# A change to a kernel

A Trainium2 kernel in Tile for eight cores. Each change is traced through the code before it is run; then its result is given, and at the end why.

## The inputs

From the reference program:

~~~python
kernel_name = 'mk_decoder_preln_d1_seqx_r8_586054'
~~~

The reference program's inputs, by name, type and shape, before any split over the cores:

~~~text
x: bfloat16 [1, 1024, 128]
ctx_1024: bfloat16 [1, 6404, 128]
L0_attn_W_dq: bfloat16 [128, 32]
L0_attn_W_uq: bfloat16 [32, 128]
L0_attn_W_dkv: bfloat16 [128, 32]
L0_attn_W_uk: bfloat16 [32, 128]
L0_attn_W_uv: bfloat16 [32, 128]
L0_attn_W_o: bfloat16 [128, 128]
L0_xattn_Wq: bfloat16 [128, 16, 8]
L0_xattn_Wk: bfloat16 [128, 16, 8]
L0_xattn_Wv: bfloat16 [128, 16, 8]
L0_xattn_Wo: bfloat16 [16, 8, 128]
L0_ffn_w_gate: bfloat16 [384, 128]
L0_ffn_w_up: bfloat16 [384, 128]
L0_ffn_w_down: bfloat16 [128, 384]
~~~

## The kernel

This version passes the check below. Parts that the changes do not touch are left out, as marked.

~~~python
import math
import ml_dtypes
import numpy as np
import concourse.bass as bass
from concourse import mybir
F32 = mybir.dt.float32
BF16 = mybir.dt.bfloat16
ALU = mybir.AluOpType
ACTF = mybir.ActivationFunctionType
AX = mybir.AxisListType
NEG = -1.0e30
MAGIC = 1.5 * 2.0**23
def input_shard_spec():
    return {}
def _const_tables():
    p = np.arange(128)
    ident = np.eye(128, dtype=np.float32)
    cent = np.eye(128, dtype=np.float32) - 1.0 / 128.0
    delta32 = np.zeros((128, 2, 4, 16), np.float32)
    e16 = np.zeros((128, 4, 16), np.float32)
    for r in range(128):
        delta32[r, (r % 32) // 16, :, r % 16] = 1.0
# ... lines 23 to 29 left out
    for r in range(128):
        for g in range(8):
            if r // 32 == g // 2 and r % 32 < 4:
                vsel[r, g] = 1.0
    tab = np.concatenate(
# ... lines 35 to 37 left out
    for c in range(8):
        i32 = (p % 32)[:, None]
        core[c, :, :256] = np.where(np.arange(256)[None, :] > 8 * i32 + c, NEG, 0.0)
        core[c, :, 256:] = np.where(
            (np.arange(128)[None, :] > 8 * i32 + c) & (i32 < 16), NEG, 0.0
        )
    f32 = np.concatenate([ident, bd, bd * (8.0 ** -0.5)], axis=1).astype(np.float32)
    return tab.astype(ml_dtypes.bfloat16), core.astype(ml_dtypes.bfloat16), f32
def kernel(tc, ins, outs):
    nc = tc.nc
    V, A, T, G = nc.vector, nc.scalar, nc.tensor, nc.gpsimd
# ... lines 49 to 57 left out
    PAD = {mybir.EngineType.PE, mybir.EngineType.Activation, mybir.EngineType.DVE}
    groups = [list(range(8))]
    PC = 3 * 128 + 3 * 8 * 17
    def sync_after(inst, target):
        tc.add_manual_dep(
            inst.ins,
            target.ins.name,
            mybir.DependencyInfo(mybir.DependencyClass.Sync, mybir.DependencyReason.DATA),
            reason="pair the row tiles",
        )
    with contextlib.ExitStack() as es:
# ... lines 69 to 75 left out
        def ps2(dtype=F32, n=1024):
            return sp.tile([128, n], dtype, tag="S", name="S")
        def pm(dtype=F32, n=512):
            return mp.tile([128, n], dtype, tag="M", name="M")
        xr = x.rearrange("(j p) d -> p j d", p=128)
        xt = cp.tile([128, 8, 128], BF16, name="xt")
        nc.sync.dma_start(out=xt[:, 0:4, :], in_=xr[:, 0:4, :])
        xm = cp.tile([128, 128], BF16, name="xm")
# ... lines 84 to 87 left out
        tab = cp.tile([128, tab_np.shape[1]], BF16, name="tab")
        nc.scalar.dma_start(out=tab[:, 0:256], in_=tab_d[:, 0:256])
        wd = cp.tile([128, 64], BF16, name="wd")
        nc.scalar.dma_start(out=wd[:, 0:32], in_=ins["L0_attn_W_dq"][:, :])
        nc.scalar.dma_start(out=wd[:, 32:64], in_=ins["L0_attn_W_dkv"][:, :])
        wu = cp.tile([64, 3, 128], BF16, name="wu")
        for k, nm in enumerate(("L0_attn_W_uq", "L0_attn_W_uk", "L0_attn_W_uv")):
            G.dma_start(
                out=wu[:, k, :], in_=ins[nm][:, :].unsqueeze(0).broadcast_to([2, 32, 128])
            )
        ctx_o = cp.tile([128, 8, 128], BF16, name="ctx_o")
# ... lines 99 to 102 left out
        wk = cp.tile([128, 128], BF16, name="wk")
        wv = cp.tile([128, 128], BF16, name="wv")
# ... lines 105 to 108 left out
        cm = cp.tile([128, 384], BF16, name="cm")
# ... lines 110 to 114 left out
        cf = cp.tile([128, f32_np.shape[1]], F32, name="cf")
        nc.sync.dma_start(out=cf[:], in_=f32_d[:])
        wq = cp.tile([128, 128], BF16, name="wq")
        wo_s = cp.tile([128, 128], BF16, name="wo_s")
        wo_x = cp.tile([128, 128], BF16, name="wo_x")
        ctx_l = cp.tile([4, 128], BF16, name="ctx_l")
# ... lines 121 to 124 left out
        wg = cp.tile([128, 3, 128], BF16, name="wg")
        nc.sync.dma_start(out=wg[:], in_=ins["L0_ffn_w_gate"].rearrange("(t p) d -> p t d", p=128))
        wup = cp.tile([128, 3, 128], BF16, name="wup")
        nc.sync.dma_start(out=wup[:], in_=ins["L0_ffn_w_up"].rearrange("(t p) d -> p t d", p=128))
        wdn = cp.tile([128, 384], BF16, name="wdn")
# ... lines 130 to 139 left out
        oall = mp.tile([128, 512], F32, tag="O", name="oall")
        wuq4 = cp.tile([64, 4, 4, 4, 8], BF16, name="wuq4")
        L = cp.tile([128, 4, 128], BF16, name="L")
        aT_s = cp.tile([128, 128], BF16, name="aT_s")
        aT_x = cp.tile([128, 128], BF16, name="aT_x")
        wq4 = cp.tile([128, 4, 4, 4, 8], BF16, name="wq4")
        v_self = cp.tile([128, 8, 8, 32], BF16, name="v_self")
        kv_o = cp.tile([128, 2, PC], BF16, name="kv_o")
        kv_c = cp.tile([128, 2 * 128 + 2 * 8 * 17], BF16, name="kv_c")
        kv_all = [cp.tile([128, 8, PC], BF16, name=f"kv_all{k}") for k in range(2)]
        slots = [cp.tile([1, 8, k], F32, name=f"slot{n}") for n, k in enumerate((1, 2, 1, 1))]
        every = cp.tile([128, 8, 128], BF16, name="every")
        ones1 = cp.tile([1, 128], F32, name="ones1")
        inv1 = cp.tile([1, 128], F32, name="inv1")
        floors = cp.tile([1, 4], F32, name="floors")
        zeros = cp.tile([128, 256], BF16, name="zeros")
        warm = cp.tile([128, 1], F32, name="warm")
        pars = [cp.tile([128, k], F32, name=f"par{n}") for n, k in enumerate((1, 2, 1, 1))]
        v_l = cp.tile([128, 8, 32], BF16, name="v_l")
        k_l = cp.tile([128, 32], BF16, name="k_l")
        cl = cp.tile([128, 4, 32], BF16, name="cl")
        qx = cp.tile([128, 2, 256], BF16, name="qx")
        qa = cp.tile([128, 512], BF16, name="qa")
        kmx = cp.tile([128, 6], BF16, name="kmx")
        kmb = cp.tile([128, 4], BF16, name="kmb")
        bnd = cp.tile([128, 2], F32, name="bnd")
        q_st = cp.tile([128, 256], BF16, name="q_st")
        m_st = cp.tile([128, 256], BF16, name="m_st")
        kv_st = cp.tile([128, 2, 384], BF16, name="kv_st")
        k_sts = cp.tile([128, 6, 128], BF16, name="k_sts")
        v_sts = cp.tile([128, 6, 136], BF16, name="v_sts")
        k_st = cp.tile([128, 128], BF16, name="k_st")
        v_st = cp.tile([128, 136], BF16, name="v_st")
        mxp = cp.tile([128, 4, 18], F32, name="mxp")
        mxx = cp.tile([128, 4], F32, name="mxx")
        unsafe = cp.tile([1, 1], mybir.dt.int32, name="unsafe")
# ... lines 176 to 206 left out
        def busy(o_, n, start=False, early=False):
            for _ in range(n):
                T.matmul(
                    out=o_[:, 0:256],
                    lhsT=zeros[:, 0:128],
                    rhs=zeros[:] if early else kh[:, 0:256],
                    start=start,
                    stop=start,
                    skip_group_check=True,
                )
        lnb = cp.tile([128, 2], F32, name="lnb")
        V.memset(lnb[:, 0:1], 1e-5)
        V.memset(lnb[:, 1:2], math.log(8.0**-0.5))
        def ln_stats(tiles, name, scaled=False, between=None):
            n = len(tiles)
            st = wp.tile([128, n, 6], F32, name=name + "_st")
            mv = wp.tile([128, n, 2], F32, name=name + "_mv")
            for k, t_ in enumerate(tiles):
                if k == 4 and between:
                    between()
                V.bn_stats(out=st[:, k, :], in_=t_)
            for k in range(n):
                V.bn_aggr(out=mv[:, k, :], in_=st[:, k, :])
            return mv, ln_rstd(mv, n, name, scaled)
        def ln_rstd(mv, n, name, scaled):
            r = wp.tile([128, n], F32, name=name + "_r")
            l = wp.tile([128, n], F32, name=name + "_l")
            A.activation(out=l[:], in_=mv[:, :, 1], func=ACTF.Ln, bias=lnb[:, 0:1])
            m = n - 1 if scaled else n
            A.activation(out=r[:, 0:m], in_=l[:, 0:m], func=ACTF.Exp, scale=-0.5)
            if scaled:
                A.activation(out=r[:, m:n], in_=l[:, m:n], func=ACTF.Exp, scale=-0.5, bias=lnb[:, 1:2])
            return r
        xT = wp.tile([128, 9, 128], BF16, name="xT")
        cs = wp.tile([128, 9, 32], F32, name="cs")
        cb = wp.tile([128, 9, 64], BF16, name="cb")
        cT = wp.tile([64, 9, 128], BF16, name="cT")
        kh = wp.tile([128, 1024], BF16, name="kh")
        kl = wp.tile([128, 1024], BF16, name="kl")
        qh = wp.tile([128, 512], BF16, name="qh")
        ql = wp.tile([128, 512], BF16, name="ql")
        wc = wp.tile([128, 2, 64], BF16, name="wc")
        SL = ((0, 5), (5, 9))
        SRC = (
# ... lines 251 to 253 left out
        rst = {}
        def q_stats(half, between=None):
            rst[half] = ln_stats(SRC[half], f"ln1{half}", half == 0, between)[1]
        def q_xT(half):
# ... lines 258 to 269 left out
        def q_c(half):
            s0, s1 = SL[half]
            pc = ps2() if half == 0 else oall
            for k in range(s1 - s0):
                wsl = slice(0, 32) if s0 + k == 4 else slice(32, 64)
                o_ = pc[:, 32 * k : 32 * k + 32]
                T.matmul(out=o_, lhsT=xT[:, s0 + k, :], rhs=wc[:, 0, wsl], start=True, stop=False)
                T.matmul(out=o_, lhsT=xT[:, s0 + k, :], rhs=wc[:, 1, wsl], start=False, stop=True)
            return pc
        def q_cs(half, pc):
            s0, s1 = SL[half]
            n = s1 - s0
            if half == 1:
                ev = wp.tile([128, 128], F32, name="cev")
# ... lines 284 to 297 left out
        def q_cT(half):
            s0, s1 = SL[half]
            n = s1 - s0
            pt = ps2(BF16, 2048) if half == 0 else pm(BF16, 1024)
            for k in range(n):
                T.transpose(out=pt[0:64, 128 * k : 128 * k + 128], in_=cb[:, s0 + k, :], identity=ident)
            (A.copy if half == 0 else V.tensor_copy)(out=cT[:, s0:s1, :].rearrange("p j t -> p (j t)"), in_=pt[0:64, 0 : 128 * n])
        def q_kq(half, pk=None):
            t0 = 0 if half == 0 else 5
            pk = pk or ps2()
            pq = pm() if half == 0 else pk[:, 512:1024]
            for r in range(4):
                T.matmul(
# ... lines 311 to 324 left out
        def q_kq_copy(half, pq, pk):
            ks = slice(512 * half, 512 * half + 512)
            qs = slice(256 * half, 256 * half + 256)
            A.copy(out=kh[:, ks], in_=pk[:, 0:512])
            V.tensor_copy(out=qh[:, qs], in_=pq[:, 0:256])
            V.tensor_tensor(out=ql[:, qs], in0=pq[:, 0:256], in1=qh[:, qs], op=ALU.subtract)
            V.tensor_tensor(out=kl[:, ks], in0=pk[:, 0:512], in1=kh[:, ks], op=ALU.subtract)
        def q_v(half):
            t0 = 0 if half == 0 else 5
            pv = oall if half == 0 else pm()
            for k in range(4):
                T.matmul(
                    out=pv[:, 128 * k : 128 * k + 128], lhsT=cT[:, t0 + k, :], rhs=wu[:, 2, :], start=True, stop=True
                )
            return pv
        def q_vcopy(half, pv, copy=A.copy):
            copy(
                out=v_self[:, 4 * half : 4 * half + 4, :, 0:16],
                in_=pv[:, 0:512].rearrange("p (j g k) -> p j g k", j=4, g=8),
            )
        mx = wp.tile([128, 2, 4, 4], F32, name="mx")
        mrow = wp.tile([128, 512], BF16, name="mrow")
        deferred = []
        def max_gen(a, u, hps=(0, 1), split=False):
            nk = 256 * (a + 1)
            k0 = 512 * u
            kn = min(512, nk - k0)
            band = k0 + kn == nk
            pss = {hp: ps2() for hp in hps if not (split and hp)}
            single = (oall, pm()) if split else None
            hgs = [hg for hg in range(4) if hg // 2 in hps]
            qc = slice(128 * a, 128 * a + 128)
            def view(t):
                return t[:].rearrange("p (b k) -> p b k", b=2)[:, :, 0:kn]
            def reduce(hp, src=None):
                if split and hp:
                    for k in range(2):
                        V.tensor_reduce(
                            out=mx[:, u, a, 2 + k : 3 + k], in_=single[k][:, 0:kn], axis=AX.X, op=ALU.max
                        )
                    return None
                return V.tensor_reduce(
                    out=mx[:, u, a, 2 * hp : 2 * hp + 2], in_=view(src or pss[hp]), axis=AX.X, op=ALU.max
                )
            def evacuate(hp):
                t = wp.tile([128, 1024], F32, name=f"mxs{a}{u}{hp}")
                A.copy(out=view(t), in_=view(pss[hp]))
                deferred.append(lambda: reduce(hp, t))
            for step in range(4 if band else 3):
                for hg in hgs:
                    rows = slice(32 * hg, 32 * hg + 32)
                    c0 = 0 if split and hg > 1 else 512 * (hg % 2)
                    ps = single[hg - 2] if split and hg > 1 else pss[hg // 2]
                    if step < 3:
                        T.matmul(
# ... lines 380 to 382 left out
                            start=step == 0,
                            stop=step == 2 and not band,
                        )
                    else:
                        T.matmul(
                            out=ps[:, c0 + kn - 256 : c0 + kn],
# ... lines 389 to 395 left out
        def max_mm(a, u, hps=(0, 1), split=False):
            for r in max_gen(a, u, hps, split):
                pass
            return r[0]
        def max_row(half):
            hs = slice(2 * half, 2 * half + 2)
            if half == 1:
                V.tensor_tensor(out=mx[:, 0, hs, :], in0=mx[:, 0, hs, :], in1=mx[:, 1, hs, :], op=ALU.max)
            V.tensor_scalar(
                out=L[:].rearrange("p a (h k) -> p a h k", k=32)[:, hs, :, 0],
                in0=mx[:, 0, hs, :],
                scalar1=-1.0,
                scalar2=None,
                op0=ALU.mult,
            )
            yield
            pmr = pm()
            for k in range(2):
                a = 2 * half + k
                T.matmul(out=pmr[:, 128 * k : 128 * k + 128], lhsT=L[:, a, :], rhs=ident, start=True, stop=True)
            V.tensor_copy(out=mrow[:, 256 * half : 256 * half + 256], in_=pmr[:, 0:256])
        def sa_geom(half, jp):
            js = (2 * jp, 2 * jp + 1)
            c0 = [max(64 * j, 256 * half) for j in js]
            w = [256 * (half + 1) - c for c in c0]
            return js, c0, w, (0, w[0])
        def sa_s(half, jp, steps, pss):
            js, c0, w, off = sa_geom(half, jp)
            for step in steps:
                for n, j in enumerate(js):
                    diag = 64 * j >= 256 * half
                    kc = slice(128 * j, 128 * j + 128)
                    qc = slice(c0[n], c0[n] + w[n])
                    if step == 4 and not diag:
                        continue
                    for hg in range(4):
                        rows = slice(32 * hg, 32 * hg + 32)
                        b0 = 512 * (hg % 2) + off[n]
                        ps = pss[hg // 2]
                        if step < 4:
                            T.matmul(
                                out=ps[:, b0 : b0 + w[n]],
                                lhsT=(kh[rows, kc], kl[rows, kc], kh[rows, kc], ones_row[rows, :])[step],
                                rhs=(qh, qh, ql, mrow)[step][rows, qc],
                                start=step == 0 and n == 0,
                                stop=step == 3,
                                skip_group_check=True,
                            )
                        else:
                            T.matmul(
                                out=ps[:, b0 : b0 + 64],
                                lhsT=negt[rows, :],
                                rhs=e16[rows, :],
# ... lines 449 to 453 left out
        def sa_e(half, jp, pss):
            _, _, w, _ = sa_geom(half, jp)
            pts, acts = [], []
            for hp in range(2):
                pt_ = pp.tile([128, 2, 512], BF16, tag="P", name="P")
# ... lines 459 to 467 left out
        UNITS = ((0,), (1,), (2,), (3,), (4,), (5,), (6, 7))
        def unit_geom(n):
            js = UNITS[n]
            c0 = [max(64 * j, 256) for j in js]
            w = [512 - c for c in c0]
            return js, c0, w, [sum(w[:k]) for k in range(len(js))]
        def unit_s(n):
            js, c0, w, off = unit_geom(n)
            ps = ps2()
            for hp in range(2):
                if hp == 1:
                    T.drain()
                for k, j in enumerate(js):
                    kc = slice(128 * j, 128 * j + 128)
                    qc = slice(c0[k], c0[k] + w[k])
                    diag = j >= 4
                    for step in range(5 if diag else 4):
                        for b in range(2):
                            hg = 2 * hp + b
                            rows = slice(32 * hg, 32 * hg + 32)
                            b0 = 512 * b + 256 * hp + off[k]
                            if step < 4:
                                T.matmul(
                                    out=ps[:, b0 : b0 + w[k]],
                                    lhsT=(kh[rows, kc], kl[rows, kc], kh[rows, kc], ones_row[rows, :])[step],
                                    rhs=(qh, qh, ql, mrow)[step][rows, qc],
                                    start=step == 0 and k == 0 and hp == 0,
                                    stop=step == 3 and not diag,
                                    skip_group_check=True,
                                )
                            else:
                                T.matmul(
                                    out=ps[:, b0 : b0 + 64],
                                    lhsT=negt[rows, :],
                                    rhs=e16[rows, :],
                                    start=False,
                                    stop=True,
                                    skip_group_check=True,
                                )
            return [ps]
        def unit_e(n, pss):
            _, _, w, _ = unit_geom(n)
            pt_ = pp.tile([128, 2, 512], BF16, tag="P", name="P")
            act = A.activation(
                out=pt_[:].rearrange("p b (h k) -> p b h k", h=2)[:, :, :, 0 : sum(w)],
                in_=pss[0][:].rearrange("p (b h k) -> p b h k", b=2, h=2)[:, :, :, 0 : sum(w)],
                func=ACTF.Exp,
            )
            return [pt_], [act]
        def unit_pv(n, pt_):
            js, c0, w, off = unit_geom(n)
            for k, j in enumerate(js):
                for g in range(8):
                    hp, ct = g // 4, g % 4
# ... lines 522 to 534 left out
        def sa_pv(half, jp, pts, hp, start):
            js, c0, w, off = sa_geom(half, jp)
            for n, j in enumerate(js):
                for ct in range(4):
                    g = 4 * hp + ct
                    b, e = ct // 2, ct % 2
                    o0 = 128 * hp + (c0[n] - 256 * half) // 2
                    T.matmul(
# ... lines 543 to 546 left out
                        ],
                        start=(start and n == 0 and hp == 0),
                        stop=False,
                        skip_group_check=True,
                    )
        def attn_t(o_ap, aT, half, name, blocked, copy=None):
            copy = copy or V.tensor_copy
            osb = wp.tile([128, 256], BF16, name=name + "_osb")
            if blocked:
                for h in range(2):
# ... lines 557 to 559 left out
                    )
            else:
                copy(out=osb[:], in_=o_ap)
            yield
# ... lines 564 to 567 left out
            rden = wp.tile([64, 2, 2, 4], F32, name=name + "_rden")
            V.reciprocal(out=rden[:], in_=tv[:, :, :, :, 16])
            av = wp.tile([64, 2, 4, 2, 8], BF16, name=name + "_av")
# ... lines 571 to 582 left out
        def attn_out(aT, wo, resid, name):
            if name == "xa":
                with tc.If(flag[0] > 0):
                    cross_guarded()
            po = pm()
            T.matmul(out=po[:, 0:128], lhsT=aT[:], rhs=wo, start=True, stop=True)
            xo = wp.tile([128, 128], F32, name=name + "_x")
            V.tensor_tensor(out=xo[:], in0=po[:, 0:128], in1=resid, op=ALU.add)
            return xo
        def cross_q(x1, half):
            st2 = wp.tile([128, 6], F32, name=f"ln2{half}_st")
            mv2 = wp.tile([128, 1, 2], F32, name=f"ln2{half}_mv")
# ... lines 595 to 598 left out
            xn2 = wp.tile([128, 128], BF16, name=f"xn2{half}")
# ... lines 600 to 605 left out
            xn2T = wp.tile([128, 64], BF16, name=f"xn2T{half}")
# ... lines 607 to 617 left out
            if half == 0:
                A.activation(out=qx[:, half, :], in_=pq[:, 0:256], func=ACTF.Copy, scale=8.0**-0.5)
            else:
                V.tensor_scalar(
                    out=qx[:, half, :], in0=pq[:, 0:256], scalar1=8.0**-0.5, scalar2=None, op0=ALU.mult
                )
        x1s = []
        def sa_finish(half):
            yield from attn_t(oall[:, 0:256], aT_s, half, f"sa{half}", True, A.copy if half == 0 else None)
            x1s.append(attn_out(aT_s, wo_s[:], xm[:], f"sa{half}"))
            yield from cross_q(x1s[-1], half)
        ctx_t = tp2.tile([128, 1024], BF16, tag="ctxT", name="ctxT")
        def prep_t():
            t1 = pm(BF16, 1024)
            for k in range(8):
                T.transpose(out=t1[:, 128 * k : 128 * k + 128], in_=ctx_o[:, k, :], identity=ident)
            for k in range(2):
                A.copy(out=ctx_t[:, 512 * k : 512 * k + 512], in_=t1[:, 512 * k : 512 * k + 512])
        def prep_k(u, copy=A.copy):
            t2 = pm()
            T.matmul(
                out=t2[:, 0:384], lhsT=wk[:], rhs=ctx_t[:, 384 * u : 384 * u + 384], start=True, stop=True
            )
            copy(out=kv_o[:, u, 0:384], in_=t2[:, 0:384])
        def prep_v(u, copy=A.copy):
            t3 = pm()
            for k in range(3):
                c = 3 * u + k
                T.matmul(
                    out=t3[:, 128 * k : 128 * k + 128],
                    lhsT=ctx_t[:, 128 * c : 128 * c + 128],
                    rhs=wv[:],
                    start=True,
                    stop=True,
                )
            copy(
                out=kv_ov[:, u, :, :, 0:16],
                in_=t3[:, 0:384].rearrange("p (c g k) -> p c g k", c=3, g=8),
            )
        def prep_send(u):
            inc = cc.remote_dma_broadcast_einops(
                kv_all[u][:], kv_o[:, u, :], remote_sem=cc.sems[u], repeat="R p f -> S p R f"
            )
            cc.wait_inc(cc.sems[u], inc, acquire=[kv_all[u][:]])
        def prep_c():
            t4 = oall
            T.matmul(out=t4[:, 0:256], lhsT=wk[:], rhs=ctx_t[:, 768:1024], start=True, stop=True)
            for k in range(2):
                T.matmul(
                    out=t4[:, 256 + 128 * k : 384 + 128 * k],
                    lhsT=ctx_t[:, 768 + 128 * k : 896 + 128 * k],
                    rhs=wv[:],
                    start=True,
                    stop=True,
                )
        def prep_c_copy():
            t4 = oall
            V.tensor_copy(out=kv_c[:, 0:256], in_=t4[:, 0:256])
            V.tensor_copy(
                out=kv_cv[:, :, :, 0:16], in_=t4[:, 256:512].rearrange("p (c g k) -> p c g k", c=2, g=8)
            )
        def prep_last():
            t1 = pm(BF16, 1024)
            T.transpose(out=t1[:, 0:4], in_=ctx_l[:], identity=ident[0:4, 0:4])
            V.tensor_copy(out=cl[:, :, 0:4], in_=t1[:, 0:4].unsqueeze(1).broadcast_to([128, 4, 4]))
            yield
            t2 = pm()
            T.matmul(out=t2[:, 0:32], lhsT=wk[:], rhs=cl[:, 0, :], start=True, stop=True)
            T.matmul(
                out=t2[:, 128:256], lhsT=cl[:].rearrange("p a b -> p (a b)"), rhs=wv[:], start=True, stop=True
            )
            V.tensor_copy(out=k_l[:], in_=t2[:, 0:32])
            V.tensor_tensor(
                out=v_l[:, :, 0:16],
                in0=t2[:, 128:256].rearrange("p (g k) -> p g k", g=8),
                in1=vsel.unsqueeze(2).broadcast_to([128, 8, 16]),
                op=ALU.mult,
            )
            V.tensor_copy(out=v_l[:, :, 16:17], in_=vsel.unsqueeze(2))
        def k_of(c):
            if c < 2:
                return kv_c[:, 128 * c : 128 * c + 128]
            u, i = (c - 2) // 24, (c - 2) % 24
            return kv_all[u][:, i // 3, 128 * (i % 3) : 128 * (i % 3) + 128]
        def v_of(c, g):
            if c < 2:
                return kv_cv[:, c, g, :]
            u, i = (c - 2) // 24, (c - 2) % 24
            o = 384 + 136 * (i % 3) + 17 * g
            return kv_all[u][:, i // 3, o : o + 17]
        def cross_s(half, st, after, tile_major=False):
            pss = [ps2(), ps2()]
            order = [(n, hg) for n in range(2) for hg in range(4)]
            if tile_major:
                order.sort(key=lambda o: o[1] // 2)
            for n, hg in order:
                kc = k_of(2 * st + n)
                if True:
                    rows = slice(32 * hg, 32 * hg + 32)
                    b0 = 512 * (hg % 2) + 256 * n
                    mm = T.matmul(
                        out=pss[hg // 2][:, b0 : b0 + 256],
                        lhsT=kc[rows, :],
                        rhs=qx[rows, half, :],
                        start=True,
                        stop=True,
                    )
                    if after is not None:
                        sync_after(mm, after)
                        after = None
            return pss
        def cross_e(pss):
            pts, acts = [], []
            for hp in range(2):
                pt_ = pp.tile([128, 2, 512], BF16, tag="P", name="P")
                acts.append(
                    A.activation(out=pt_[:].rearrange("p a b -> p (a b)"), in_=pss[hp][:], func=ACTF.Exp)
                )
                pts.append(pt_)
            return pts, acts
        def cross_pv(base, st, pts, hp, start):
            for n in range(2):
                for ct in range(4):
                    g = 4 * hp + ct
                    b, e = ct // 2, ct % 2
                    T.matmul(
                        out=oall[32 * ct : 32 * ct + 17, base + 128 * hp : base + 128 * hp + 128],
                        lhsT=v_of(2 * st + n, g),
                        rhs=pts[hp][:, b, 256 * n + 128 * e : 256 * n + 128 * e + 128],
                        start=(start and hp == 0 and n == 0),
                        stop=False,
                        skip_group_check=True,
                    )
        def cross_last(half, base):
            ps = ps2()
            for hg in range(4):
                rows = slice(32 * hg, 32 * hg + 32)
                T.matmul(out=ps[rows, 0:256], lhsT=k_l[rows, :], rhs=qx[rows, half, :], start=True, stop=True)
            yield from last_pv(ps, base)
        def last_pv(ps, base):
            yield
            pt_ = pp.tile([128, 2, 512], BF16, tag="P", name="P")
            A.activation(out=pt_[:, 0, 0:256], in_=ps[:, 0:256], func=ACTF.Exp)
            yield
            for g in range(8):
                ct, e = g % 4, g % 2
                T.matmul(
                    out=oall[32 * ct : 32 * ct + 32, base + 128 * (g // 4) : base + 128 * (g // 4) + 128],
                    lhsT=v_l[:, g, :],
                    rhs=pt_[:, 0, 128 * e : 128 * e + 128],
                    start=False,
                    stop=True,
                    skip_group_check=True,
                )
        LIMIT = 60.0
        flag = []
        def bound_k(n):
            if n < 4:
                src = kv_all[n // 2][:, 4 * (n % 2) : 4 * (n % 2) + 4, 0:384]
                V.tensor_reduce(out=kmx[:, n : n + 1], in_=src, axis=AX.XY, op=ALU.max, apply_absolute_value=True)
            else:
                for m, src in ((4, kv_c[:, 0:256]), (5, k_l[:])):
                    V.tensor_reduce(
                        out=kmx[:, m : m + 1], in_=src, axis=AX.X, op=ALU.max, apply_absolute_value=True
                    )
        def bound_q():
            for hg in range(4):
                rows = slice(32 * hg, 32 * hg + 32)
                V.tensor_reduce(out=kmb[rows, hg : hg + 1], in_=kmx[rows, :], axis=AX.X, op=ALU.max)
            qf = qx[:].rearrange("p h q -> p (h q)")
            V.scalar_tensor_tensor(out=qa[:], in0=qf, scalar=-1.0, in1=qf, op0=ALU.mult, op1=ALU.max)
            yield
            pb = pm()
            for a in range(4):
                T.matmul(
                    out=pb[:, 4 * a : 4 * a + 4], lhsT=qa[:, 128 * a : 128 * a + 128], rhs=kmb[:], start=True, stop=True
                )
            V.tensor_reduce(out=bnd[:, 0:1], in_=pb[:, 0:16], axis=AX.X, op=ALU.max)
            G.partition_all_reduce(bnd[:, 1:2], bnd[:, 0:1], 128, bass.bass_isa.ReduceOp.absmax)
            V.tensor_scalar(out=unsafe[:], in0=bnd[0:1, 1:2], scalar1=LIMIT, scalar2=None, op0=ALU.is_gt)
        def bound_load():
            flag.append(nc.values_load(unsafe[:], min_val=0, max_val=1))
        def cross_guarded():
            qf = qx[:].rearrange("p h q -> p (h q)")
            with tc.For_i(0, 4) as a:
                V.tensor_copy(out=q_st[:, 0:128], in_=qf[:, bass.ds(a * 128, 128)])
                def piece(k_rows, w, n):
                    for hp in range(2):
# ... lines 806 to 820 left out
                        )
                piece(lambda rows: kv_c[rows, 0:256], 256, slice(0, 1))
                piece(lambda rows: k_l[rows, 0:4], 4, slice(1, 2))
                with tc.For_i(0, 8) as r:
                    for u in range(2):
                        V.tensor_copy(out=kv_st[:, u, :], in_=kv_all[u][:, bass.ds(r, 1), 0:384])
                        piece(lambda rows: kv_st[rows, u, 0:384], 384, bass.ds(r + (2 + 8 * u), 1))
                V.tensor_reduce(out=mxx[:], in_=mxp[:], axis=AX.X, op=ALU.max)
                V.tensor_scalar(
                    out=L[:, 0, :].rearrange("p (h k) -> p h k", k=32)[:, :, 0],
                    in0=mxx[:],
                    scalar1=-1.0,
                    scalar2=None,
                    op0=ALU.mult,
                )
# ... lines 836 to 838 left out
            with tc.For_i(0, 2) as half:
                V.tensor_copy(out=q_st[:], in_=qf[:, bass.ds(half * 256, 256)])
                V.tensor_copy(out=m_st[:], in_=mrow[:, bass.ds(half * 256, 256)])
                def chunk():
                    pss = [ps2(), ps2()]
                    for hg in range(4):
                        rows = slice(32 * hg, 32 * hg + 32)
                        o_ = pss[hg // 2][:, 512 * (hg % 2) : 512 * (hg % 2) + 256]
                        T.matmul(out=o_, lhsT=k_st[rows, :], rhs=q_st[rows, :], start=True, stop=False)
                        T.matmul(out=o_, lhsT=ones_row[rows, :], rhs=m_st[rows, :], start=False, stop=True)
                    for hp in range(2):
                        pt_ = pp.tile([128, 2, 512], BF16, tag="P", name="P")
                        A.activation(
                            out=pt_[:, :, 0:256],
                            in_=pss[hp][:].rearrange("p (b k) -> p b k", b=2)[:, :, 0:256],
                            func=ACTF.Exp,
                        )
                        for ct in range(4):
                            T.matmul(
                                out=oall[32 * ct : 32 * ct + 17, 128 * hp : 128 * hp + 128],
                                lhsT=v_st[:, 17 * (4 * hp + ct) : 17 * (4 * hp + ct) + 17],
                                rhs=pt_[:, ct // 2, 128 * (ct % 2) : 128 * (ct % 2) + 128],
                                start=False,
                                stop=False,
                                skip_group_check=True,
                            )
                for ct in range(4):
                    T.matmul(
                        out=oall[32 * ct : 32 * ct + 32, 0:256],
                        lhsT=zeros[:, 0:32],
                        rhs=kh[:, 0:256],
                        start=True,
                        stop=False,
                        skip_group_check=True,
                    )
                with tc.For_i(0, 2) as c:
                    V.tensor_copy(out=k_st[:], in_=kv_c[:, 0:256].rearrange("p (c k) -> p c k", c=2)[:, bass.ds(c, 1), :])
                    V.tensor_copy(out=v_st[:], in_=kv_c[:, 256:].rearrange("p (c k) -> p c k", c=2)[:, bass.ds(c, 1), :])
                    chunk()
                with tc.For_i(0, 8) as r:
                    for u in range(2):
                        src = kv_all[u][:, bass.ds(r, 1), :]
                        V.tensor_copy(out=k_sts[:, 3 * u : 3 * u + 3, :], in_=src[:, :, 0:384])
                        V.tensor_copy(out=v_sts[:, 3 * u : 3 * u + 3, :], in_=src[:, :, 384:])
                    with tc.For_i(0, 6) as k:
                        V.tensor_copy(out=k_st[:], in_=k_sts[:, bass.ds(k, 1), :])
                        V.tensor_copy(out=v_st[:], in_=v_sts[:, bass.ds(k, 1), :])
                        chunk()
                ps = ps2()
                for hg in range(4):
                    rows = slice(32 * hg, 32 * hg + 32)
                    T.matmul(out=ps[rows, 0:256], lhsT=k_l[rows, :], rhs=q_st[rows, :], start=True, stop=False)
                    T.matmul(
                        out=ps[rows, 0:256], lhsT=ones_row[rows, 0:32], rhs=m_st[rows, :], start=False, stop=True
                    )
                for _ in last_pv(ps, 0):
                    pass
                for _ in attn_t(oall[:, 0:256], aT_x, half, "xg", False):
                    pass
        BASE = (256, 0)
        def pipeline(steps, bg, pss, loose):
            def s_of(step, after):
                if step[0] == "x":
                    return cross_s(step[1], step[2], None if i in loose else after, i in loose)
                return unit_s(step[1])
            def e_of(step, pss):
                return cross_e(pss) if step[0] == "x" else unit_e(step[1], pss)
            def pv_of(step, pts, hp, first):
                if step[0] == "x":
                    cross_pv(BASE[step[1]], step[2], pts, hp, first)
                elif hp == 0:
                    unit_pv(step[1], pts[0])
            exps = []
            i = 0
            seen = set()
            prev = None
            for i, step in enumerate(steps):
                pts, acts = e_of(step, pss)
                exps += acts
                if i + 1 < len(steps):
                    kinds = [k[0] for k in steps[max(i - 1, 0) : i + 2]]
                    after_unit = len(kinds) == 3 and kinds[0] == "s"
                    if kinds[-1] == "s":
                        n = 3 if after_unit else 1
                    else:
                        n = 1 if kinds[-2] == "s" else 8 if after_unit else 7 if i == 0 else 2 if i < 5 else 5
                    if True:
                        base = BASE[step[1]] if step[0] == "x" else 0
                        busy(oall[:, base : base + 256], n)
                    pss = s_of(steps[i + 1], exps[-2])
                if prev is not None:
                    pv_of(prev[0], prev[1], 1, False)
                first = step[0] == "x" and step[1] not in seen
                if first:
                    seen.add(step[1])
                pv_of(step, pts, 0, first)
                prev = (step, pts)
                for fn in bg.get(i, ()):
                    fn()
            pv_of(prev[0], prev[1], 1, False)
        qx0 = q_xT(0)
        next(qx0)
        pw = pm()
        T.matmul(out=pw[:, 0:64], lhsT=cent, rhs=wd[:], start=True, stop=True)
        next(qx0)
        def w_split():
            V.tensor_copy(out=wc[:, 0, :], in_=pw[:, 0:64])
            V.tensor_tensor(out=wc[:, 1, :], in0=pw[:, 0:64], in1=wc[:, 0, :], op=ALU.subtract)
        q_stats(0, w_split)
        pc = q_c(0)
        prep_t()
        busy(oall, 4, True, True)
        for _ in q_cs(0, pc):
            pass
        q_cT(0)
        prep_c()
        pk = ps2()
        busy(pk[:, 512:1024], 2, True, True)
        for r in range(4):
            V.tensor_copy(
                out=wuq4[:, r, :, r, :], in_=wu[:, 0, :].rearrange("p (g r d) -> p g r d", g=4, r=4)[:, :, r, :]
            )
        q_stats(1)
        prep_c_copy()
        pq, pk = q_kq(0, pk)
        q_kq_copy(0, pq, pk)
        next(q_xT(1))
        red = max_mm(0, 0, split=True)
        red(0)
        red(1)
        red = max_mm(1, 0)
        prep_k(0)
        qcs = q_cs(1, q_c(1))
        next(qcs)
        tl = [ps2()]
        busy(tl[0], 2, True)
        prep_v(0)
        pv = q_v(0)
        q_vcopy(0, pv)
        prep_send(0)
        for r in range(4):
            G.tensor_copy(
                out=wq4[:, r, :, r, :], in_=wq[:].rearrange("p (g r d) -> p g r d", g=4, r=4)[:, :, r, :]
            )
        red(0)
# ... lines 984 to 989 left out
        next(qcs)
        next(mrow0, None)
        sa_s(0, 0, (1, 2, 4, 3), ss0)
        next(qcs, None)
        p0, _ = sa_e(0, 0, ss0)
        q_cT(1)
# ... lines 996 to 1002 left out
        V.tensor_copy(out=qh[:, 256:512], in_=pq[:, 0:256])
        V.tensor_copy(out=kh[:, 512:1024], in_=pk[:, 0:512])
        V.tensor_tensor(out=ql[:, 256:512], in0=pq[:, 0:256], in1=qh[:, 256:512], op=ALU.subtract)
# ... lines 1006 to 1010 left out
        V.tensor_tensor(out=kl[:, 512:1024], in0=pk[:, 0:512], in1=kh[:, 512:1024], op=ALU.subtract)
# ... lines 1012 to 1023 left out
        next(fin)
        e20(1)
        m21 = max_gen(2, 1)
        for _ in range(4):
            m21t = next(m21)[1]
        busy(m21t, 2)
        r21, e21 = next(m21)
        next(fin)
        busy(m21t, 2)
        next(fin, None)
        busy(m21t, 2)
        r21(0)
        pss0 = cross_s(0, 0, None)
        r21(1)
        last = prep_last()
        def dequant(w_ap, name):
            w4 = w_ap.rearrange("p (b k) -> p b k", k=32)
            s = wp.tile([128, 12], F32, name=name + "_s")
            V.tensor_reduce(out=s[:], in_=w4, axis=AX.X, op=ALU.max, apply_absolute_value=True)
            V.tensor_scalar(out=s[:], in0=s[:], scalar1=1.0 / 7.0, scalar2=1e-12, op0=ALU.mult, op1=ALU.max)
            si = wp.tile([128, 12], F32, name=name + "_si")
            V.reciprocal(out=si[:], in_=s[:])
            wn = wp.tile([128, 12, 32], F32, name=name + "_wn")
            V.tensor_tensor(out=wn[:], in0=w4, in1=si[:].unsqueeze(2).broadcast_to([128, 12, 32]), op=ALU.mult)
            V.tensor_scalar(out=wn[:], in0=wn[:], scalar1=MAGIC, scalar2=MAGIC, op0=ALU.add, op1=ALU.subtract)
            V.tensor_scalar(out=wn[:], in0=wn[:], scalar1=-8.0, scalar2=7.0, op0=ALU.max, op1=ALU.min)
            wb = wp.tile([128, 384], BF16, name=name + "_wb")
            V.tensor_tensor(
                out=wb[:].rearrange("p (b k) -> p b k", k=32),
                in0=wn[:],
                in1=s[:].unsqueeze(2).broadcast_to([128, 12, 32]),
                op=ALU.mult,
            )
            yield
            wT = cp.tile([128, 384], BF16, name=name + "_wT")
            wts[name] = wT
            tp = pm(BF16, 1024)
            for t in range(3):
                T.transpose(out=tp[:, 128 * t : 128 * t + 128], in_=wb[:, 128 * t : 128 * t + 128], identity=ident)
            V.tensor_copy(out=wT[:], in_=tp[:, 0:384])
        def max_tail(u, hp):
            max_mm(3, u, (hp,))(hp)
        wts = {}
        steps = [("x", 0, k) for k in range(8)]
        xs = iter(range(8, 25))
        for n, gap in enumerate((2, 2, 2, 1, 1, 1, 0)):
            steps.append(("s", n))
            steps += [("x", 0, next(xs)) for _ in range(gap)]
        steps += [("x", 0, k) for k in xs]
        sa_end = steps.index(("s", 6))
        b0 = len(steps)
        steps += [("x", 1, k) for k in range(25)]
        fin1 = sa_finish(1)
        bg = {k: [] for k in range(len(steps))}
        def at(k, gen):
            bg[k].append(lambda: next(gen, None))
        mrow1 = max_row(1)
        cl0, cl1 = cross_last(0, 256), cross_last(1, 0)
        bq = bound_q()
        bg[0] += [lambda: max_tail(0, 0)]
        bg[1] += [lambda: max_tail(0, 1)]
        bg[2] += [lambda: max_tail(1, 0)]
        bg[3] += [lambda: max_tail(1, 1)]
        bg[4] += deferred
        bg[12] += [lambda: q_vcopy(1, q_v(1), V.tensor_copy)]
        at(5, mrow1)
        at(6, mrow1)
        bg[4] += [lambda: prep_k(1, V.tensor_copy)]
        bg[9] += [lambda: prep_v(1, V.tensor_copy), lambda: prep_send(1)]
        at(8, last)
        at(10, last)
        for k in range(3):
            at(b0 - 5 + k, cl0)
            at(b0 + 7 + k, cl1)
        loose = {1, 2, 3, 4, b0 - 4, b0 + 8}
        bg[12] += [lambda: bound_k(0), lambda: bound_k(1)]
        bg[14] += [lambda: bound_k(2), lambda: bound_k(3), lambda: bound_k(4)]
        for k in range(sa_end + 1, b0):
            at(k, fin1)
        xa0 = attn_t(oall[:, 256:512], aT_x, 0, "xa0", False)
        for k in range(b0 + 1, b0 + 5):
            at(k, xa0)
        at(b0 + 10, bq)
        at(b0 + 12, bq)
        bg[b0 + 16] += [bound_load]
        for n, (w_ap, name) in enumerate(
            ((wg[:].rearrange("p t d -> p (t d)"), "wg"), (wup[:].rearrange("p t d -> p (t d)"), "wu"), (wdn[:], "wd"))
        ):
            d = dequant(w_ap, name)
            at(b0 + 12 + 3 * n, d)
            at(b0 + 14 + 3 * n, d)
        pipeline(steps, bg, pss0, loose)
        pad.close()
        x1 = x1s[-1]
        wgT, wuT, wdT = wts["wg"], wts["wu"], wts["wd"]
        for _ in attn_t(oall[:, 0:256], aT_x, 1, "xa1", False):
            pass
        x2 = attn_out(aT_x, wo_x[:], x1[:], "xa")
        mv3, r3 = ln_stats([x2[:]], "ln3")
        xn3 = wp.tile([128, 128], F32, name="xn3")
        V.tensor_scalar(
            out=xn3[:], in0=x2[:], scalar1=mv3[:, 0, 0:1], scalar2=r3[:], op0=ALU.subtract, op1=ALU.mult
        )
        def global_scale(n, stats, k, floor=None):
            G.partition_all_reduce(pars[n][:], stats[:], 128, bass.bass_isa.ReduceOp.absmax)
            inc = cc.remote_dma_broadcast_einops(
                slots[n][:], pars[n][0:1, :], remote_sem=cc.sems[2 + n], repeat="R p f -> S p R f"
            )
            cc.wait_inc(cc.sems[2 + n], inc, acquire=[slots[n][:]])
            bp = pm()
            T.matmul(
                out=bp[:, 8 * k : 9 * k],
                lhsT=ones1[:],
                rhs=floor[0:1, :] if floor else floors[:, n : n + 1].broadcast_to([1, k]),
                start=True,
                stop=True,
            )
            T.matmul(
                out=bp[:, 0 : 8 * k],
                lhsT=inv1[:],
                rhs=slots[n][:].rearrange("p r k -> p (r k)"),
                start=True,
                stop=True,
            )
            sc = wp.tile([128, k], F32, name=f"sc{n}")
            V.tensor_reduce(
                out=sc[:], in_=bp[:, 0 : 9 * k].rearrange("p (r k) -> p k r", k=k), axis=AX.X, op=ALU.max
            )
            si = wp.tile([128, k], F32, name=f"si{n}")
            V.reciprocal(out=si[:], in_=sc[:])
            return sc, si
        def absmax(out_ap, in_ap):
            V.tensor_reduce(out=out_ap, in_=in_ap, axis=AX.X, op=ALU.max, apply_absolute_value=True)
        def quant(out_ap, in_ap, sc):
            V.tensor_scalar(out=out_ap, in0=in_ap, scalar1=sc, scalar2=MAGIC, op0=ALU.mult, op1=ALU.add)
            V.tensor_scalar(
                out=out_ap, in0=out_ap, scalar1=MAGIC + 32767.0, scalar2=MAGIC - 32768.0, op0=ALU.min, op1=ALU.max
            )
        def scaled(out_ap, in_ap, sc):
            V.tensor_scalar(out=out_ap, in0=in_ap, scalar1=MAGIC, scalar2=sc, op0=ALU.subtract, op1=ALU.mult)
        def ft(name, n=384, k=F32):
            return wp.tile([128, n], k, name=name)
        pad.enter_context(tc.manual_schedule(engines={mybir.EngineType.DVE}))
        st0, st1, st2, st3 = (ft(f"st{n}", k) for n, k in enumerate((1, 2, 1, 1)))
        absmax(st0[:], xn3[:])
        tA = ps2()
# ... lines 1170 to 1175 left out
        pgs = [ps2(), ps2()]
        for u, w in enumerate((wgT, wuT)):
            for t in range(3):
                T.matmul(
# ... lines 1180 to 1195 left out
        V.tensor_scalar(out=sg[:], in0=sg[:], scalar1=MAGIC, scalar2=MAGIC + 65535.0, op0=ALU.max, op1=ALU.min)
        V.scalar_tensor_tensor(out=hh[:], in0=sg[:], scalar=MAGIC, in1=gq[:], op0=ALU.subtract, op1=ALU.mult)
# ... lines 1198 to 1207 left out
        V.scalar_tensor_tensor(out=oo[:], in0=tq[:], scalar=MAGIC, in1=uq[:], op0=ALU.subtract, op1=ALU.mult)
        absmax(st3[:], oo[:])
        s2t, f3, s3 = (ft(n, 1) for n in ("s2t", "f3", "s3"))
        V.tensor_scalar(out=s2t[:], in0=s2[:], scalar1=1.0 / 65536.0, scalar2=None, op0=ALU.mult)
        V.tensor_scalar(out=f3[0:1, :], in0=i2[0:1, :], scalar1=65536.0e-12, scalar2=None, op0=ALU.mult)
        u3, q3 = global_scale(3, st3, 1, f3)
        oq = ft("oq", 384, BF16)
        V.tensor_scalar(out=tq[:], in0=oo[:], scalar1=q3[:, 0:1], scalar2=MAGIC, op0=ALU.mult, op1=ALU.add)
        V.tensor_scalar(
            out=tq[:], in0=tq[:], scalar1=MAGIC + 32767.0, scalar2=MAGIC - 32768.0, op0=ALU.min, op1=ALU.max
        )
        V.tensor_scalar(out=oq[:], in0=tq[:], scalar1=MAGIC, scalar2=None, op0=ALU.subtract)
        V.tensor_tensor(out=s3[:], in0=u3[:], in1=s2t[:], op=ALU.mult)
        pd = ps2()
# ... lines 1222 to 1238 left out
~~~

## The check

Each version is built for the chip and then run in the instruction-level simulator with its race detector on. The run must end, and the outputs must be finite and agree with the reference within bounds. A version can fail by a data race, a semaphore race, a deadlock, NaN or inf, wrong values, a read of memory that it has not written, or a refusal by the build. The simulator fills memory that was never written with NaN and refuses most reads of bytes that still belong to an earlier tile. Tile gives a tile its slot at its first write; tiles of one tag take their slots in the order in which the code first writes them, while other ready work may be reordered; a deadlock over slots is found when the kernel is built.

## Change 1, to the kernel above

~~~diff
--- before.py
+++ after.py
@@ -705,12 +705,14 @@
             u, i = (c - 2) // 24, (c - 2) % 24
             o = 384 + 136 * (i % 3) + 17 * g
             return kv_all[u][:, i // 3, o : o + 17]
-        def cross_s(half, st, after, tile_major=False):
+        def cross_s(half, st, after, tile_major=False, mid=None):
             pss = [ps2(), ps2()]
             order = [(n, hg) for n in range(2) for hg in range(4)]
             if tile_major:
                 order.sort(key=lambda o: o[1] // 2)
-            for n, hg in order:
+            for k, (n, hg) in enumerate(order):
+                if k == 4 and mid:
+                    mid()
                 kc = k_of(2 * st + n)
                 if True:
                     rows = slice(32 * hg, 32 * hg + 32)
@@ -899,7 +901,7 @@
         def pipeline(steps, bg, pss, loose):
             def s_of(step, after):
                 if step[0] == "x":
-                    return cross_s(step[1], step[2], None if i in loose else after, i in loose)
+                    return cross_s(step[1], step[2], None if i in loose else after, i in loose, mids.get(i))
                 return unit_s(step[1])
             def e_of(step, pss):
                 return cross_e(pss) if step[0] == "x" else unit_e(step[1], pss)
@@ -921,7 +923,7 @@
                     if kinds[-1] == "s":
                         n = 3 if after_unit else 1
                     else:
-                        n = 1 if kinds[-2] == "s" else 8 if after_unit else 7 if i == 0 else 2 if i < 5 else 5
+                        n = 1 if kinds[-2] == "s" else 8 if after_unit else 7 if i == 0 else 2 if i < 6 else 5
                     if True:
                         base = BASE[step[1]] if step[0] == "x" else 0
                         busy(oall[:, base : base + 256], n)
@@ -1080,14 +1082,9 @@
         mrow1 = max_row(1)
         cl0, cl1 = cross_last(0, 256), cross_last(1, 0)
         bq = bound_q()
-        bg[0] += [lambda: max_tail(0, 0)]
-        bg[1] += [lambda: max_tail(0, 1)]
-        bg[2] += [lambda: max_tail(1, 0)]
-        bg[3] += [lambda: max_tail(1, 1)]
-        bg[4] += deferred
-        bg[12] += [lambda: q_vcopy(1, q_v(1), V.tensor_copy)]
-        at(5, mrow1)
-        at(6, mrow1)
+        mids = {i: lambda k=k: max_tail(k // 2, k % 2) for k, i in enumerate((1, 2, 4, 5))}
+        bg[2] += [deferred[0]]
+        bg[3] += [deferred[1]]
         bg[4] += [lambda: prep_k(1, V.tensor_copy)]
         bg[9] += [lambda: prep_v(1, V.tensor_copy), lambda: prep_send(1)]
         at(8, last)
@@ -1095,7 +1092,7 @@
         for k in range(3):
             at(b0 - 5 + k, cl0)
             at(b0 + 7 + k, cl1)
-        loose = {1, 2, 3, 4, b0 - 4, b0 + 8}
+        loose = {1, 2, 3, 4, 5, 6, b0 - 4, b0 + 8}
         bg[12] += [lambda: bound_k(0), lambda: bound_k(1)]
         bg[14] += [lambda: bound_k(2), lambda: bound_k(3), lambda: bound_k(4)]
         for k in range(sa_end + 1, b0):
~~~

### Trace

1. The diff, in order.
   - Hunk 1: `cross_s` gains `mid=None` and calls it at `k == 4`, between the fourth and fifth score matmul. This touches tag "S".
   - Hunk 2: `s_of` passes `mids.get(i)`.
   - Hunk 3: the `busy` count is 2 for `i < 6` instead of `i < 5`. This touches `oall`.
   - Hunk 4: the four `max_tail` entries leave `bg[0..3]`; `bg[4] += deferred` leaves; the `bg[12]` entry with `q_vcopy(1, q_v(1), V.tensor_copy)` leaves; both `at(.., mrow1)` entries leave. In come `mids` at 1, 2, 4, 5, `bg[2] += [deferred[0]]` and `bg[3] += [deferred[1]]`.
   - Hunk 5: `loose` gains 5 and 6.

2. Hunk 1, the split of the eight matmuls. With `tile_major`, `order` sorted by `hg // 2` is (0,0), (0,1), (1,0), (1,1), then (0,2), (0,3), (1,2), (1,3). At `k == 4` all four writes to `pss[0]` have been issued and `pss[1]` has had none. The keys of `mids`, 1, 2, 4 and 5, all lie in the new `loose`, so every call with a `mid` is tile major. The inner loop name `k` is local to `cross_s`; the lambda binds its own `k=k`, giving (0,0), (0,1), (1,0), (1,1) for i = 1, 2, 4, 5. `mids` is assigned before `pipeline(steps, ...)` is called, so the closure finds it.

3. Does the tile in the middle cause a slot deadlock? A "S" tile is 1024 fp32, 4 KiB, two of the eight banks. The `sp` pool line is left out; `oall` takes one bank and tag "M" at least one, so at most three "S" slots fit. Taking three at i = 1: step 1's pair holds two slots, A and B. The new `pss[0]` takes C, the tile of `max_tail(0, 0)` takes A once step 1's first exp is done, and `pss[1]` takes B once the second is done. Both exps were written earlier, by `e_of`, and wait for matmuls already issued.
   At i = 2 the new `pss[0]` takes A after the DVE reduce that `max_mm(3, 0, (0,))(0)` wrote. That reduce waits only for its own matmuls. The mid tile and `pss[1]` then take the slots of step 2's exps. At i = 3 there is no mid. At i = 4 and 5 the pattern repeats. No wait points forward in the program, so no cycle appears at three slots. `max_gen` is partly left out; its printed part writes one `ps2()` tile for one `hp`.

4. Hunks 3 and 5. `busy` multiplies `zeros` with `kh` and has `start=False`; at i = 5 it issues two such matmuls where the old code issued five. They add zero to `oall[:, 256:512]`, so the count only changes timing. With 5 and 6 loose, `after` is None, so the manual edge to an exp goes away. The data edges from `kc`, `qx` and the slot release remain, and Tile derives them. Different row tiles write different banks here: within one `pss` tile `b0 = 512 * (hg % 2) + ...` separates the two `hg` by one bank of 512 fp32, and `hg // 2` separates tiles. This closes by addresses.

5. `deferred[0]` and `deferred[1]`: are there two entries? Each `evacuate` call appends one. `e20(1)` is printed; other calls may lie in the left-out lines 1012 to 1023. The length cannot be formed, so nothing rests on it. The closures read an SBUF copy that ACT writes earlier in the program.

6. Hunk 4, the removed `mrow1`. `mrow1 = max_row(1)` remains, a generator. Nothing of a generator runs until `next`. Old callers: `at(5, mrow1)` ran up to the `yield` (the combination of `mx[:, 0]` with `mx[:, 1]` and the write of `L` columns), and `at(6, mrow1)` ran the rest, with
   `V.tensor_copy(out=mrow[:, 256 * half : 256 * half + 256], in_=pmr[:, 0:256])`.
   For half = 1 this writes `mrow[:, 256:512]`. Does another line now advance it? The hunk's counts, 14 old lines and 9 new, match its printed lines, and the offsets +2, +2 and -3 of the other hunks leave no room for another addition. The new `mids` call only `max_tail`; `bg[2]` and `bg[3]` hold only the deferred reduces. `mrow0` writes columns 0 to 255. `mrow1` is created after all the left-out lines before the pipeline. So the second half of `max_row` never enters the kernel.

7. Who reads those columns? `steps` begins with eight ("x", 0, k), so index 8 is ("s", 0). At i = 7, `s_of(steps[8], ...)` calls `unit_s(0)`: js = (0,), c0 = max(0, 256) = 256, w = 256. In step 3 the operands are `ones_row[rows, :]` and `mrow[rows, 256:512]`, for hg = 0 to 3. A middle unit, n = 4: c0 = 256, the same columns. The last, n = 6: js = (6, 7), c0 = 384 and 448, reading 384:512 and 448:512. All these lie in the unwritten half.
   Can an earlier line fill them? `mrow = wp.tile([128, 512], BF16, name="mrow")` has no memset beside it. `cross_guarded` touches `mrow`, but its call is in `attn_out` for "xa", after the pipeline. No printed line writes these bytes before the read, so the PE reads memory never written. The simulator's fill there is NaN.

8. The removed `q_vcopy(1, q_v(1), V.tensor_copy)`. It wrote `v_self[:, 4:8, :, 0:16]`. No printed replacement exists; the other printed call is `q_vcopy(0, pv)`. Units with j of 4 to 7 need those key tiles in `unit_pv`, which is partly left out. Unit 4 comes after unit 0, so this second missing producer is met later. Whether a left-out memset pre-fills `v_self` is unknown; it does not change the first fault.

9. Other checks on hunk 4. `max_tail` still fills `mx[:, :, 3, :]`, which nothing consumes now. The removed `pm()` uses only shorten the "M" sequence, and no wait loses its increment, since Tile builds the waits from what remains.

10. Weighing. The placing of `max_tail` inside `cross_s` holds together at three slots, and the loosened edges leave the data edges. The certain fault on every schedule is that `mrow[:, 256:512]` has lost its only writer before `unit_s(0)` reads it; the missing upper half of `v_self` ranks after it. The forecast is a failure by a read of never-written memory. NaN spreading from the same bytes is the other name it could carry.

Verdict before the run: it reads memory that it has not written, or goes out of bounds (chance of passing: 3 in 100).

### Result

The version read memory that it had not written, or went out of bounds.

~~~text
concourse.bass_interp.WorkerFailure: Worker process crashed during simulation: 1 (exit code 1), 2 (exit code 1), 3 (exit code 1), 4 (exit code 1), 5 (exit code 1), 6 (exit code 1), 7 (exit code 1), 8 (exit code 1)
Worker 1 raised RuntimeError: Attempt to read data for sbuf tensor mrow_236 (id: 76) accessed memory that's uninitialized
(The other workers' errors are in this exception's `raised`, and on stderr.)
~~~

## Trying a fix

Steps 6 and 7 found this fault: the message's `mrow_236` is `mrow`, whose columns 256:512 lost their writer with both `at(.., mrow1)` entries. A repair must advance `mrow1` twice before `unit_s(0)` at i = 7, and restore the `v_self` producer that step 8 misses.

~~~diff
--- before.py
+++ after.py
@@ -1086,4 +1086,7 @@
         bg[2] += [deferred[0]]
         bg[3] += [deferred[1]]
+        bg[12] += [lambda: q_vcopy(1, q_v(1), V.tensor_copy)]
+        at(5, mrow1)
+        at(6, mrow1)
         bg[4] += [lambda: prep_k(1, V.tensor_copy)]
         bg[9] += [lambda: prep_v(1, V.tensor_copy), lambda: prep_send(1)]
~~~

The last `max_tail` is written inside `cross_s` at i = 5, and `bg[5]` runs after it, so `max_row(1)` reads finished maxima; `bg[6]` then fills `mrow` before i = 7. The upper `v_self` half is written at 12, before unit 4 at index 19. The remaining risks are a third `deferred` entry from a left-out line, whose reduce would be lost, and a slot or ordering fault behind the first one. Both look unlikely. Chance of passing: 87 in 100.

The patched version passed the check.

The run confirms that the two `at` lines give `mrow` its writer before `unit_s(0)`, and that nothing behind the first fault stopped the check; the patched version was not run on a chip. The patch cures the fault and keeps `mids`, the wider `loose` and both early `deferred` reduces. It gives up only the deletion of three entries. No run tested the `q_vcopy` line alone, so its need rests on step 8's reading.

## Why change 1 failed

The rule that decides the case is the check's own: the simulator refuses most reads of bytes that nothing has written, and it refused this read of `mrow` as a matmul's `rhs`. Before the change, two `next` calls in `bg[5]` and `bg[6]` carried `mrow1` through its copy into `mrow`, ahead of the first unit.

A chip would be harmed too (not run). The code never writes this half's negated row maxima to `mrow`, so leftover bytes would be added to the scores. A constant shift could cancel in the normalisation, but large or NaN leftovers would not.

The trace in hindsight. The forecast was right. Steps 6 and 7 decided it, and they hold.

The recount agrees: the fourth hunk has 14 old and 9 new lines, the first columns are 256 for units 0 and 4 and 384 and 448 for the two tiles of unit 6, and `busy` falls from five to two at i = 5.

Some steps rested on left-out lines: three "S" slots (step 3), the `mrow0` columns (step 6) and a possible pre-fill of `v_self` (step 8). Step 5 left the length of `deferred` open. The build of the failing version indexed `deferred[1]`, so there are at least two entries.

The patched version keeps `mids`, the wider `loose` and both `deferred` indices, so in the simulator they build and run together.

To carry over. When background work is rescheduled and entries that advance a generator are deleted, check that some line still advances it past each write that a later line reads, ahead of that reader. Creating the generator emits no instruction.
